# A change to a kernel

A Trainium2 kernel in raw Bass. Each change is traced through the code before it is run; then its result is given, and at the end why.

## The inputs

The reference program's inputs, by name, type and shape:

~~~text
x: float32 [3125, 256]
src: int32 [100000]
dst: int32 [100000]
edge_type_8: int32 [100000]
edge_weight: float32 [100000]
node_vec: float32 [3125]
L0_gnn_W1: float32 [256, 128]
L0_gnn_b1: float32 [128]
L0_gnn_W2: float32 [128, 64]
L0_gnn_b2: float32 [64]
L0_gnn_W3: float32 [64, 128]
L0_gnn_b3: float32 [128]
L0_gnn_W4: float32 [128, 256]
L0_gnn_b4: float32 [256]
L1_gnn_gat_w: float32 [256, 256]
L1_gnn_gat_a_src: float32 [4, 64]
L1_gnn_gat_a_tgt: float32 [4, 64]
L1_gnn_gat_b: float32 [256]
L1_gnn_ln_local_g: float32 [256]
L1_gnn_ln_local_b: float32 [256]
L1_gnn_ln_global_g: float32 [256]
L1_gnn_ln_global_b: float32 [256]
L1_gnn_ln2_g: float32 [256]
L1_gnn_ln2_b: float32 [256]
L1_gnn_in_proj_w: float32 [512, 256]
L1_gnn_conv_w: float32 [256, 4]
L1_gnn_conv_b: float32 [256]
L1_gnn_x_proj_w: float32 [48, 256]
L1_gnn_dt_proj_w: float32 [256, 16]
L1_gnn_dt_proj_b: float32 [256]
L1_gnn_A_log: float32 [256, 16]
L1_gnn_D_param: float32 [256]
L1_gnn_out_proj_w: float32 [256, 256]
L1_gnn_wl: float32 [256, 256]
L1_gnn_wg: float32 [256, 256]
L1_gnn_ff1_w: float32 [512, 256]
L1_gnn_ff1_b: float32 [512]
L1_gnn_ff2_w: float32 [256, 512]
L1_gnn_ff2_b: float32 [256]
L2_gnn_weights: float32 [3, 8, 256, 256]
L2_gnn_roots: float32 [3, 256, 256]
L2_gnn_biases: float32 [3, 256]
L3_gnn_W: float32 [256, 128]
L3_gnn_attn_l: float32 [2, 64]
L3_gnn_attn_r: float32 [2, 64]
L3_gnn_gat_bias: float32 [128]
L3_gnn_lin_W: float32 [128, 256]
L3_gnn_lin_b: float32 [256]
~~~

## The kernel

This version passes the check below. Parts that the changes do not touch are left out, as marked.

~~~python
from contextlib import ExitStack
import concourse.bass as bass
from concourse import mybir
F32, BF16, F16, I32 = mybir.dt.float32, mybir.dt.bfloat16, mybir.dt.float16, mybir.dt.int32
ALU, ACT, AX = mybir.AluOpType, mybir.ActivationFunctionType, mybir.AxisListType
P = 128
N = 3125
D = 256
T = -(-N // P)
NP = T * P
E = 100000
C = -(-E // P)
CT = -(-C // P)
G_SUM = 4
PAD = NP - 1
HALF = NP // 2
REL = 8
BANK = 512
BANKS = [(b, min(b + BANK, NP)) for b in range(0, NP, BANK)]
NEG = -2.0 ** 100
EPS = 1e-5
J = 800
NJ = NP // J
GD = 16
NG = NP // GD
PER = P // GD
# ... lines 27 to 33 stand in the diff
NP0 = P // GP
FAR_OFF = 20000.0
class Shared:
    pass
class Tick:
    def __init__(self, sem, eng=None):
        self.sem, self.eng, self.n, self.i, self.per, self.base = sem, eng, 0, None, 0, 0
    def loop(self, i, per):
        self.base, self.n, self.i, self.per = self.n, 0, i, per
    def end(self, turns):
        assert self.n == self.per, (self.n, self.per)
        self.n, self.i = self.base + turns * self.per, None
    def value(self):
        return self.n if self.i is None else self.i * self.per + (self.base + self.n)
    def __call__(self, ins):
        ins.then_inc(self.sem, 1)
        self.n += 1
        self.eng.wait_ge(self.sem, self.value())
class Phase:
    def __init__(self, nc, name):
        self.nc, self.name, self.ctx = nc, name, ExitStack()
    def __enter__(self):
        self.ctx.__enter__()
        return self
    def __exit__(self, *e):
        return self.ctx.__exit__(*e)
    def sb(self, name, shape, dt=F32):
        return self.ctx.enter_context(self.nc.sbuf_tensor(f"{self.name}_{name}", shape, dt))
    def ps(self, name, shape, dt=F32):
        return self.ctx.enter_context(self.nc.psum_tensor(f"{self.name}_{name}", shape, dt))
    def sem(self, name):
        return self.ctx.enter_context(self.nc.semaphore(f"{self.name}_{name}"))
    def sems(self, *names):
        return [self.sem(n) for n in names]
    def pool_sems(self, g, n):
        return [g.pool_sems.pop(0) for _ in range(n)]
    def block(self):
        return self.ctx.enter_context(self.nc.Block())
def constants(nc, g):
    with Phase(nc, "const") as ph:
        s_fill, s_sel = ph.sems("fill", "sel")
        num = ph.sb("num", [P, NP], I32)
        off = ph.sb("off", [P, NG], I32)
        base = ph.sb("base", [P, T], I32)
        lanes = ph.sb("lanes", [P, P, Q], I32)
        s_iota, s_cast = ph.sems("iota", "cast")
        block = ph.block()
        @block.gpsimd
        def _(pool):
            nc.gpsimd.memset(g.ident[:, :], 1.0).then_inc(s_fill, 1)
            nc.gpsimd.memset(g.ones[:, :], 1.0)
            nc.gpsimd.memset(g.ones16[:, :], 1.0)
            nc.gpsimd.memset(g.zeros[:, :], 0.0)
            pool.wait_ge(s_fill, 1)
            nc.gpsimd.affine_select(out=g.ident[:, :], in_=g.ident[:, :], compare_op=ALU.is_equal, fill=0.0,
                                    base=0, pattern=[[-1, P]], channel_multiplier=1).then_inc(s_sel, 1)
            pool.wait_ge(s_sel, 1)
            nc.gpsimd.tensor_copy(g.ident16[:, :], g.ident[:, :])
            nc.gpsimd.iota(num[:, :], [[1, NP]], base=-HALF, channel_multiplier=0).then_inc(s_iota, 1)
            nc.gpsimd.iota(off[:, :], [[1, NG]], base=0, channel_multiplier=0).then_inc(s_iota, 1)
            nc.gpsimd.iota(base[:, :], [[P, T]], base=-HALF, channel_multiplier=0).then_inc(s_iota, 1)
            nc.gpsimd.iota(lanes[:, :, :], [[1, P], [0, Q]], base=0, channel_multiplier=0).then_inc(s_iota, 1)
        @block.vector
        def _(dve):
            dve.wait_ge(s_iota, 4)
            nc.vector.tensor_copy(g.tile_base[:, :], base[:, :]).then_inc(s_cast, 1)
            nc.vector.tensor_copy(g.lanes[:, :, :], lanes[:, :, :]).then_inc(s_cast, 1)
            nc.vector.tensor_copy(g.numbers[:, :], num[:, :]).then_inc(s_cast, 1)
            nc.vector.tensor_copy(g.group_number[:, :], off[:, :]).then_inc(s_cast, 1)
def edge_tables(nc, g, src, dst, kind):
    full = E // P
    tail = E - full * P
    R = CT - 1
    H = NG // 2
    W = CT * P
    with Phase(nc, "edge") as ph:
# ... lines 110 to 117 left out
        cnum = ph.sb("cnum", [H, C])
        cnumi = ph.sb("cnumi", [H, C], I32)
        hit = ph.sb("hit", [H, C])
        low = ph.sb("low", [H, C])
        tmp = ph.sb("tmp", [H, C])
# ... lines 123 to 130 left out
        turns, rounds = ph.sb("turns", [1, 1]), ph.sb("rounds", [1, 1])
# ... lines 132 to 139 left out
        def _(pool):
            nc.gpsimd.memset(raw[:, :, R, :], PAD).then_inc(s_fill, 1)
            nc.gpsimd.iota(cnumi[:, :], [[1, C]], base=0, channel_multiplier=0).then_inc(s_io, 1)
# ... lines 143 to 183 left out
        def _(dve):
# ... lines 185 to 204 left out
            nc.vector.tensor_copy(g.key_group[:, 0:C], bits[:, 3, 0:C])
            nc.vector.memset(g.key_group[:, C:], -1.0)
# ... lines 207 to 213 left out
            nc.vector.tensor_copy(g.fine_group[:, 0:C], fine[:, 3, 0:C])
            nc.vector.memset(g.fine_group[:, C:], -1.0)
# ... lines 216 to 219 left out
            for h in range(3):
                v(nc.vector.tensor_scalar(tmp[:, :], row[:, 0, 0:C], edge0[:, h, 1:2], None, ALU.is_lt))
                v(nc.vector.scalar_tensor_tensor(hit[:, :], row[:, 1, 0:C], edge0[:, h, 0:1], tmp[:, :], ALU.is_ge, ALU.mult))
# ... lines 223 to 228 left out
            first, count, ones = (work[:, k, :] for k in range(3))
# ... lines 230 to 239 left out
            v(nc.vector.tensor_scalar(first, flat[:, 0, :], 1e6, float(C - 1), ALU.add, ALU.min))
            nc.vector.tensor_tensor(count, flat[:, 1, :], first, ALU.subtract)
            v(nc.vector.tensor_scalar(first_t, low_t, 1e6, float(C - 1), ALU.add, ALU.min))
            v(nc.vector.tensor_scalar(last_t, upto_t, 1.0, None, ALU.subtract))
            whole(count, Q)
            for x in (first_t, last_t):
                v(nc.vector.tensor_scalar(x, x, 1.0 / G_SUM, 0.5 / G_SUM - 0.5, ALU.mult, ALU.add))
# ... lines 247 to 251 left out
            v(nc.vector.scalar_tensor_tensor(same_t[:, 2:], wide_t[:, 1:T - 1], float(LEAST), same_t[:, 2:], ALU.is_ge, ALU.mult))
# ... lines 253 to 255 left out
            v(nc.vector.tensor_scalar(steps_t, steps_t, float(LEAST), None, ALU.max))
            v(nc.vector.memset(steps_t[:, 0:1], 0.0))
            v(nc.vector.tensor_reduce(turns[:, :], steps_t, AX.X, ALU.add))
            v(nc.vector.tensor_copy(rounds[:, :], turns[:, :]))
            whole(rounds[:, :], SLOTS)
            nc.vector.tensor_copy(g.turns[:, :], rounds[:, :])
            v(nc.vector.scalar_tensor_tensor(turns[:, :], rounds[:, :], float(SLOTS), turns[:, :], ALU.mult, ALU.subtract))
            v(nc.vector.tensor_tensor(steps_t[:, T - 1:T], steps_t[:, T - 1:T], turns[:, :], ALU.add))
            for k, what in enumerate((first, count)):
                nc.vector.tensor_copy(g.groups[:, :, k, :], what[:, 0:NG].rearrange("o (t q) -> o t q", q=PER))
                nc.vector.tensor_copy(g.fine_groups[:, :, k, :], what[:, NG:NG + NP0].rearrange("o (t q) -> o t q", q=PER))
            nc.vector.tensor_scalar(g.spans[:, 0:T, 0], first_t, float(G_SUM), None, ALU.mult)
            nc.vector.tensor_copy(g.spans[:, 0:T, 1], steps_t)
            v(nc.vector.tensor_scalar(wide_t, first_t, 1.0, 0.0, ALU.subtract, ALU.max))
            nc.vector.tensor_scalar(g.spans[:, 0:T, 2], wide_t, float(G_SUM), None, ALU.mult)
            nc.vector.tensor_scalar(g.spans[:, 0:T - 1, 3], first_t[:, 1:T], float(G_SUM), None, ALU.mult)
# ... lines 272 to 276 left out
def span_of(nc, eng, g, t, table):
    why = "made by edge_tables within these bounds"
    eng.reg_load(table, g.spans[0:1, bass.ds(t, 1), :].rearrange("o t k -> o (t k)"))
    first, count, shared, after = (eng.snap(r) for r in table)
    chunk = lambda c: nc.s_assert_within(c, 0, CT * P - G_SUM, skip_runtime_bounds_check_because=why)
    return (chunk(first), nc.s_assert_within(count, LEAST, -(-C // G_SUM) + SLOTS - 1, skip_runtime_bounds_check_because=why),
            chunk(shared), chunk(after))
def step_start(nc, chunk):
    return nc.s_assert_within(chunk, 0, CT * P - G_SUM, skip_runtime_bounds_check_because="spans end near C")
def adjacency(nc, g):
    with Phase(nc, "adj") as ph:
# ... lines 288 to 309 left out
        def tiles(eng, step):
            step(0, 0, 0)
            with eng.Fori(0, T // 2, 1) as i:
# ... lines 313 to 315 left out
        def _(dve):
# ... lines 317 to 324 left out
            with dve.Fori(0, T, 1) as t:
                dve.reg_load(table, g.groups[0:1, bass.ds(t, 1), :, :].rearrange("o t k q -> o (t k q)"))
                for k in range(PER):
                    first, count = group_of(nc, dve, table, k)
                    with dve.Fori(0, count, 1) as j:
                        c = step_start(nc, first + j * Q)
# ... lines 331 to 361 left out
        def _(pe):
# ... lines 363 to 369 left out
            def group(n, k):
                _, count = group_of(nc, pe, table, k)
# ... lines 372 to 374 left out
                with pe.Fori(0, count, 1) as j:
# ... lines 376 to 398 left out
            def step(t, u, i):
                after = not isinstance(t, int)
                pe.reg_load(table, g.groups[0:1, bass.ds(t, 1), :, :].rearrange("o t k q -> o (t k q)"))
                for k in range(PER):
                    group(t * PER + k, k)
                    if after and 1 <= k <= NBK:
                        turn(t - 1, 1 - u, k - 1)
                    if after and k == NBK + 1:
# ... lines 407 to 416 left out
        def _(act):
# ... lines 418 to 425 left out
            def step(t, u, i):
                after = not isinstance(t, int)
                for k in range(PER):
# ... lines 429 to 433 left out
                    if after and 1 <= k <= NBK:
# ... lines 435 to 437 left out
                if after:
# ... lines 439 to 486 left out
def first_counts(nc, g, firsts):
    whole, below = firsts.whole, firsts.below
    with Phase(nc, "cnt") as ph:
# ... lines 490 to 503 left out
        def _(dve):
# ... lines 505 to 512 left out
            with dve.Fori(0, tiles, 1) as t:
                dve.reg_load(table, g.fine_groups[0:1, bass.ds(t, 1), :, :].rearrange("o t k q -> o (t k q)"))
                for k in range(PER):
                    first, count = group_of(nc, dve, table, k)
                    with dve.Fori(0, count, 1) as j:
                        c = step_start(nc, first + j * Q)
# ... lines 519 to 536 left out
        def _(pe):
# ... lines 538 to 550 left out
            def group(n, k):
                _, count = group_of(nc, pe, table, k)
# ... lines 553 to 555 left out
                with pe.Fori(0, count, 1) as j:
# ... lines 557 to 566 left out
            def step(t, after):
                pe.reg_load(table, g.fine_groups[0:1, bass.ds(t, 1), :, :].rearrange("o t k q -> o (t k q)"))
                for k in range(PER):
                    group(t * PER + k, k)
                    if after or k:
# ... lines 572 to 577 left out
        def _(act):
# ... lines 579 to 594 left out
            def step(t, after):
                for k in range(PER):
                    n = t * PER + k
                    counted(n, k)
                    if after or k:
# ... lines 600 to 604 left out
class Weights:
    def __init__(self, nc, name, ph, g, loads, turns=()):
        self.nc, self.g, self.loads, self.turns = nc, g, loads, turns
        self.blocks = []
        for n, (w, out) in enumerate(turns):
# ... lines 610 to 613 left out
        self.raw = [ph.sb(f"{name}_raw{n}", [min(P, w.shape[0]), -(-w.shape[0] // P), w.shape[1]]) for n, (w, _) in enumerate(turns)]
# ... lines 615 to 617 left out
    def load(self, sp):
        for (w, _), r in zip(self.turns, self.raw):
# ... lines 620 to 625 left out
    def turn(self, pe):
        pe.wait_ge(self.s_raw, 16 * len(self.turns))
# ... lines 628 to 632 left out
    def copy(self, act):
        for b, (n, o, no, k, ni) in enumerate(self.blocks):
            act.wait_ge(self.s_t, b + 1)
            self.nc.scalar.copy(self.turns[n][1][0:ni, k // P, o:o + no], self.tp[b % 2][0:ni, 0:no]).then_inc(self.s_c, 1)
def project(nc, name, g, x, weights, width, store, scale=None, extra=None, ones_at=None):
# ... lines 638 to 640 left out
    with Phase(nc, name) as ph:
# ... lines 642 to 651 left out
        def turns(eng, step):
            with eng.Fori(0, T // 2, 1) as i:
# ... lines 654 to 657 left out
        def _(sp):
# ... lines 659 to 664 left out
            turns(sp, step)
# ... lines 666 to 690 left out
        def _(act):
# ... lines 692 to 694 left out
            turns(act, step)
        @block.vector
        def _(dve):
# ... lines 698 to 716 left out
            turns(dve, step)
        @block.gpsimd
        def _(pool):
# ... lines 720 to 723 left out
            turns(pool, step)
            pool.wait_ge(s_st[0], (T - T // 2) * 16 * nst)
            pool.wait_ge(s_st[1], (T // 2) * 16 * nst)
def aggregate(nc, name, g, F, y, out, beside=None, y_dram=None):
    U = 5
    W = 3 * F
    with Phase(nc, name) as ph:
# ... lines 731 to 740 left out
        def strips_of(eng, i):
            return (eng.value_load(g.strips_before[0:1, 1:2], min_val=1, max_val=2),
                    eng.value_load(g.strips_before[0:1, bass.ds(i, 1)], min_val=0, max_val=2 * T))
        @block.sync
        def _(sp):
            if y_dram is not None:
                sp.dma_start(y[:, :, :], nodes(y_dram)).then_inc(s_y, 16)
            with sp.Fori(0, T // U, 1) as i:
                count, before = strips_of(sp, i)
                for u in range(U):
                    with sp.Fori(0, count, 1) as q:
# ... lines 752 to 756 left out
        def _(pe):
# ... lines 758 to 761 left out
            with pe.Fori(0, T // U, 1) as i:
                count, before = strips_of(pe, i)
                for u in range(U):
# ... lines 765 to 767 left out
                    with pe.Fori(0, count, 1) as q:
# ... lines 769 to 836 left out
    def act(self, nc, act, x, before=None):
# ... lines 838 to 853 left out
def load_x(nc, g, x, x_dram, firsts):
    with Phase(nc, "loadx") as ph:
# ... lines 856 to 865 left out
        def _(dve):
            nc.vector.memset(none[:, :], 0.0).then_inc(s_z, 1)
            trips = dve.value_load(g.low_tiles[0:1, 0:1], min_val=1, max_val=T)
# ... lines 869 to 884 left out
        def _(pe):
            trips = pe.value_load(g.low_tiles[0:1, 0:1], min_val=1, max_val=T)
# ... lines 887 to 893 left out
        def _(act):
            trips = act.value_load(g.low_tiles[0:1, 0:1], min_val=1, max_val=T)
# ... lines 896 to 1078 left out
        self.before = ph.sb("before", [P, NP], BF16)
# ... lines 1080 to 1165 left out
def attention(nc, name, g, H, pr_dram, scores, agg_dram, by_target, floor=None, side=None):
    with Phase(nc, name) as top:
# ... lines 1168 to 1244 left out
        with Phase(nc, f"{name}x") as ph:
# ... lines 1246 to 1268 left out
            def columns(eng, i, k):
                j, hp = place(i, k)
                return (j * J if isinstance(j, int) else eng.snap(j * J)), hp
            def rounds(eng, step, i, k, some):
# ... lines 1273 to 1278 left out
                with eng.Fori(some[0], some[-1] + 1, 1) as r:
# ... lines 1280 to 1374 left out
            def _(act):
# ... lines 1376 to 1414 left out
                first = range(1)
                rounds(act, step, 0, 0, first)
                with act.Fori(0, NB // 2 - 1, 1) as i:
                    for k in range(2):
# ... lines 1419 to 1421 left out
                        rounds(act, step, i + k, 1 - k, first)
# ... lines 1423 to 1426 left out
                rounds(act, step, NB // 2 - 1, 1, first)
# ... lines 1428 to 1457 left out
def heads_to_nodes(nc, name, g, H, agg_dram, out, floor=None):
    with Phase(nc, name) as ph:
# ... lines 1460 to 1465 left out
        def turns(eng, step):
            with eng.Fori(0, T // 2, 1) as i:
# ... lines 1468 to 1471 left out
        def _(sp):
# ... lines 1473 to 1478 left out
            turns(sp, step)
        @block.tensor
        def _(pe):
# ... lines 1482 to 1488 left out
            turns(pe, step)
        @block.vector
        def _(dve):
# ... lines 1492 to 1505 left out
            turns(dve, step)
# ... lines 1507 to 1594 left out
def local_branch(nc, g, early, late, x_dram, gat_w, a_src, a_tgt, gat_b, gain, shift, hl_dram, raw_dram, z_dram):
# ... lines 1596 to 1598 left out
    weights, inT = (out for _, out in early.turns)
# ... lines 1600 to 1681 left out
def banked_products(nc, ph, name, block, jobs, evict):
# ... lines 1683 to 1695 left out
    def _(act):
        for q, (n, a, b) in enumerate(todo):
            act.wait_ge(s_mm, q + 1)
            evict(n, a, b, mm[q % 4][0:jobs[n][0], 0:b - a]).then_inc(s_ev, 1)
class MambaWeights:
    def __init__(self, nc, g, ph, conv_w, conv_b, x_w, dt_w, dt_b, A_log, D_par, out_w):
        S, R, K = 16, 16, 4
# ... lines 1703 to 1716 left out
    S, R, K = 16, 16, 4
# ... lines 1718 to 2156 left out
def residual_norm(nc, name, x_dram, h_dram, x_out, gain=None, shift=None, beside=None):
    with Phase(nc, name) as ph:
# ... lines 2159 to 2192 left out
        if beside and beside.turns:
# ... lines 2194 to 2217 left out
def relational_stack(nc, g, before, x_dram, weights, roots, biases, h):
    L = 3
    tables = [nc.dram_tensor(f"rel_table{n}", (REL * NP, PIECES * D), BF16).ap() for n in range(2)]
# ... lines 2221 to 2223 left out
    with Phase(nc, "rel") as top:
# ... lines 2225 to 2231 left out
        for n in range(L):
            if n < L - 1:
                gather_sum(nc, f"rel{n}s", g, tables[n % 2], own,
                           then=(lambda w, n=n: pieces(w, n + 1), bias[:, n + 1, :], tables[(n + 1) % 2]))
            else:
                gather_sum(nc, f"rel{n}s", g, tables[n % 2], own, out=h)
def gather_sum(nc, name, g, table, own, out=None, then=None):
    B, R = G_SUM, SLOTS
    WIDE = (REL + 1) * D
    NC = REL // 2
    with Phase(nc, name) as ph:
# ... lines 2243 to 2252 left out
        if then:
            load_weights, next_bias, next_table = then
# ... lines 2255 to 2258 left out
            both = ph.ps("both", [P, BANK])
# ... lines 2260 to 2274 left out
        def _(sp):
            if then:
# ... lines 2277 to 2279 left out
            turns = turns_of(sp, g)
            with sp.Fori(0, turns, 1) as i:
                for u in range(R):
                    sp.wait_ge(s_in[u], (i + 1) * (16 * B))
                    sp.sem_inc(s_landed, 1)
        @block.gpsimd
        def _(pool):
            turns = turns_of(pool, g)
            with pool.Fori(0, turns, 1) as i:
                for u in range(R):
                    pool.wait_ge(s_at, i * R + (u + 1))
                    pool.wait_ge(s_used, i * R + (u + 1))
                    pool.sem_inc(g.waited, 1)
                    for k in range(B):
                        n = u * B + k
                        pool.indirect_dma_start(rows[k][:, u, :], None, table,
                                                bass.IndirectOffsetOnAxis(ap=at[:, n:n + 1], axis=0)).then_inc(s_in[u], 16)
        @block.vector
        def _(dve):
            dve.sem_inc(s_res, 1)
            table = [dve.alloc_register(f"{name}_span{k}") for k in range(4)]
            rows_in, seen = dve.alloc_register(f"{name}_rows_in"), dve.alloc_register(f"{name}_seen")
            dve.reg_mov(rows_in, 0)
            dve.reg_mov(seen, 0)
            most = (T + 1) * (-(-C // B) + R)
            def numbers(chunk):
                q = dve.snap(rows_in, min_val=0, max_val=most)
                slot = dve.snap(q % R)
                dve.wait_ge(s_landed, q + 1)
                nc.vector.tensor_copy(at[:, bass.ds(dve.snap(slot * B), B)], g.rows[:, bass.ds(chunk, B)]).then_inc(s_at, 1)
                dve.reg_alu(rows_in, rows_in, 1, ALU.add)
            def targets(chunk, base):
                v = dve.snap(seen, min_val=0, max_val=most)
                slot = dve.snap(v % R)
                dve.wait_ge(s_seen, v + 1)
                mine = lane[:, bass.ds(slot, 1), :]
                nc.vector.tensor_scalar(mine.rearrange("p a q -> p (a q)"), g.dsts[:, bass.ds(chunk, B)],
                                        base, None, ALU.subtract).then_inc(s_lane, 1)
                dve.wait_ge(s_lane, v + 1)
                nc.vector.tensor_tensor(hot[:, bass.ds(slot, 1), :, :].rearrange("p a n q -> p (a n) q"), g.lanes[:, :, :],
                                        mine.to_broadcast([P, P, B]), ALU.is_equal).then_inc(s_hot, 1)
                dve.reg_alu(seen, seen, 1, ALU.add)
            def edges(t, first, j):
                numbers(step_start(nc, first + (j + 1) * B))
                targets(step_start(nc, first + j * B), g.tile_base[:, bass.ds(t, 1)])
            def evict(t, u, i):
                if isinstance(t, int) and t == 0:
                    if not then:
                        dve.wait_ge(s_st[u], 16)
                    dve.sem_inc(s_part, 1)
                    nc.vector.tensor_copy(res[u][:, :], own_of(0)).then_inc(s_res, 1)
                    return
                dve.wait_ge(s_sum, t + 1)
                if then:
                    dve.wait_ge(s_tp, t + 1)
                else:
                    dve.wait_ge(s_st[u], (i + 1) * 16)
                nc.vector.tensor_tensor(res[u][:, :], acc[u][:, 0:D], own_of(t), ALU.add).then_inc(s_part, 1)
                dve.wait_ge(s_part, t + 1)
                nc.vector.tensor_tensor(res[u][:, :], res[u][:, :], acc[u][:, D:2 * D], ALU.add).then_inc(s_res, 1)
            def keep(t):
                dve.wait_ge(s_root, t + 1)
                dve.wait_ge(s_res, t + 2)
                nc.vector.tensor_tensor(own_of(t), mo[:, :], next_bias, ALU.add).then_inc(s_own, 1)
            def remainders(t, u):
                for n in range(NC):
                    dve.wait_ge(s_hi, t * NC + (n + 1))
                    nc.vector.tensor_tensor(rest[n][:, :, :], product(n), prod[u][:, pair(n), 0, :], ALU.subtract).then_inc(s_rest, 1)
            def lowest(t, u):
                for n in range(NC):
                    dve.wait_ge(s_mid, t * NC + (n + 1))
                    nc.vector.tensor_tensor(prod[u][:, pair(n), 2, :], rest[n][:, :, :], prod[u][:, pair(n), 1, :],
                                            ALU.subtract).then_inc(s_low, 1)
            def step(t, u, i, second):
                first, count, shared, after = span_of(nc, dve, g, t, table)
                if isinstance(t, int) and t == 1:
                    numbers(first)
# ... lines 2357 to 2373 stand in the diff
                targets(step_start(nc, first + last * B), g.tile_base[:, bass.ds(t, 1)])
            step(1, 1, 0, False)
            with dve.Fori(0, T // 2 - 1, 1) as i:
                step(2 * i + 2, 0, i, True)
                step(2 * i + 3, 1, i + 1, True)
            step(T - 1, 0, T // 2 - 1, True)
            if then:
                remainders(T - 2, 1)
                keep(T - 2)
            evict(T - 1, 0, T // 2)
            if then:
                lowest(T - 2, 1)
                keep(T - 1)
                dve.wait_ge(s_low, (T - 1) * NC)
                remainders(T - 1, 0)
                lowest(T - 1, 0)
                dve.wait_ge(s_own, T + 1)
                folded(nc, dve, own, dense, s_dsum, s_fold)
        @block.tensor
        def _(pe):
            pe.sem_inc(s_used, R - 1)
            pe.sem_inc(s_seen, R)
            if then:
                pe.sem_inc(s_tp, 1)
                pe.sem_inc(s_own, 1)
                pe.sem_inc(s_rest, NC)
                pe.sem_inc(s_dense, 2)
                passes = passes_of(pe, g)
                nc.tensor.matmul(dense[:, :], g.zeros[:, 0:P], g.zeros[:, :], start=True, stop=False)
            pe.sem_inc(s_sum, 1)
            table = [pe.alloc_register(f"{name}_span{k}") for k in range(4)]
            rows_in, seen = pe.alloc_register(f"{name}_rows_in"), pe.alloc_register(f"{name}_seen")
            pe.reg_mov(rows_in, 0)
            pe.reg_mov(seen, 0)
            most = (T + 1) * (-(-C // B) + R)
            def operands(hot_slot, row_slot):
                of_row = lambda k: rows[k][:, bass.ds(row_slot, 1), :].rearrange("p a d -> p (a d)")
                hots = [hot[:, bass.ds(hot_slot, 1), :, k].rearrange("p a n -> p (a n)") for k in range(B)]
                most_two = [of_row(k)[:, 0:2 * D] for k in range(B)]
                least = [of_row(k)[:, 2 * D:3 * D] for k in range(B)]
                for k in range(B):
                    nc.tensor.lower_ap(most_two[k])
                for k in range(B):
                    nc.tensor.lower_ap(least[k])
                for k in range(B):
                    nc.tensor.lower_ap(hots[k], for_matmul_weights=True)
                return hots, most_two, least
            def visit(a, of_visit, fresh, ends, after=None):
                hots, most_two, least = of_visit
                for k in range(B):
                    one = nc.tensor.matmul(acc[a][:, :], hots[k], most_two[k], start=fresh and k == 0, stop=False)
                    if k == 0 and ends:
                        one.then_inc(s_used, 1)
                    last = nc.tensor.matmul(acc[a][:, D:2 * D], hots[k], least[k], start=False, stop=False)
                    if k == B - 1:
                        last.then_inc(s_seen, 1)
                    if after:
                        after(k)
                pe.reg_alu(seen, seen, 1, ALU.add)
            def again(a):
                v = pe.snap(seen, min_val=0, max_val=most)
                hot_slot = pe.snap(v % R)
                q = pe.snap(rows_in, min_val=0, max_val=most)
                row_slot = pe.snap((q + (R - 1)) % R)
                of_visit = operands(hot_slot, row_slot)
                pe.wait_ge(s_hot, v + 1)
                visit(a, of_visit, True, False)
            def add(a, fresh=False, after=None):
                v = pe.snap(seen, min_val=0, max_val=most)
                hot_slot = pe.snap(v % R)
                q = pe.snap(rows_in, min_val=0, max_val=most)
                row_slot = pe.snap(q % R)
                of_visit = operands(hot_slot, row_slot)
                pe.wait_ge(s_hot, v + 1)
                pe.wait_ge(s_landed, q + (R + 1))
                visit(a, of_visit, fresh, True, after)
                pe.reg_alu(rows_in, rows_in, 1, ALU.add)
            def end(a):
                nc.tensor.matmul(acc[a][:, 0:1], g.zeros[:, 0:P], g.zeros[:, 0:1], start=False, stop=True).then_inc(s_sum, 1)
            def turn(t, u):
                pe.wait_ge(s_res, t + 2)
                if not isinstance(t, int):
                    pe.wait_ge(s_turn, t)
                for k in range(2):
                    last = nc.tensor.transpose(tp[:, k * P:(k + 1) * P], res[u][:, k * P:(k + 1) * P], g.ident[:, :])
                last.then_inc(s_tp, 1)
            def root(t):
                pe.wait_ge(s_turn, t + 1)
                pe.wait_ge(s_own, t + 1)
                for k in range(2):
                    last = nc.tensor.matmul(mo[:, :], turned[:, k, :], w[:, k, REL * D:], start=k == 0, stop=k == 1)
                last.then_inc(s_root, 1)
            def half(t, n, k):
                if k == 0:
                    pe.wait_ge(s_rest, t * NC + (n + 1))
                ins = nc.tensor.matmul(mm[n][:, :], turned[:, k, :], w[:, k, n * BANK:(n + 1) * BANK], start=k == 0, stop=k == 1)
                if k == 1:
                    ins.then_inc(s_mm, 1)
            if then:
                pe.wait_ge(s_w, (REL + 1) * 16)
            def first_sum(t, u):
                dense_sum(nc, pe, g, t, u, passes, prod, cnt, dense, s_low, s_cnt, s_dense)
            def step(t, u, second):
                _, count, _, _ = span_of(nc, pe, g, t, table)
                fresh = isinstance(t, int) and t == 1
                if not fresh:
                    again(u)
                if not then:
                    add(u, fresh)
                    with pe.Fori(1, count, 1) as j:
                        add(u)
                    end(u)
                    return
                def turning(k):
                    if k == 0:
                        turn(t - 1, 1 - u)
                def early(k):
                    if k == 0:
                        root(t - 1)
# ... lines 2493 to 2507 stand in the diff
                step(2 * i + 3, 1, True)
            step(T - 1, 0, True)
            if then:
                turn(T - 1, 0)
                root(T - 1)
                for n in range(NC):
                    half(T - 1, n, 0)
                    half(T - 1, n, 1)
                first_sum(T - 2, 1)
                first_sum(T - 1, 0)
                nc.tensor.matmul(dense[:, 0:1], g.zeros[:, 0:P], g.zeros[:, 0:1], start=False, stop=True).then_inc(s_dsum, 1)
        @block.scalar
        def _(act):
            for u in range(2):
                act.sem_inc(s_st[u], 16)
            def top(t, u, i):
                act.wait_ge(s_tp, t + 2)
                nc.scalar.activation(turned[:, :, :].rearrange("p k n -> p (k n)"), tp[:, :], ACT.Relu).then_inc(s_turn, 1)
                act.wait_ge(s_st[u], (i + 1) * 16)
                counts_in(act, g, t, cnt[u], s_cnt[u], s_dense)
                for n in range(NC):
                    act.wait_ge(s_mm, t * NC + (n + 1))
                    nc.scalar.copy(prod[u][:, pair(n), 0, :], product(n)).then_inc(s_hi, 1)
            def middle(t, u):
                for n in range(NC):
                    act.wait_ge(s_rest, t * NC + (n + 1 + NC))
                    nc.scalar.copy(prod[u][:, pair(n), 1, :], rest[n][:, :, :]).then_inc(s_mid, 1)
            def store(t, u):
                a = t * P if isinstance(t, int) else act.snap(t * P)
                if then:
                    act.wait_ge(s_low, t * NC + NC)
                    act.sem_inc(g.waited, 1)
                    act.dma_start(node_rows(next_table)[bass.ds(a, P), :],
                                  prod[u][:, :, :, :].rearrange("p r k d -> p (r k d)")).then_inc(s_st[u], 16)
                else:
                    act.wait_ge(s_res, t + 2)
                    nc.scalar.activation(res[u][:, :], res[u][:, :], ACT.Sigmoid).then_inc(s_act, 1)
                    act.wait_ge(s_act, t + 1)
                    act.sem_inc(g.waited, 1)
                    act.dma_start(out[bass.ds(a, P), :], res[u][:, :]).then_inc(s_st[u], 16)
            def step(t, u, i, second):
                if not then:
                    store(t - 1, 1 - u)
                    return
                if second:
                    middle(t - 2, u)
                top(t - 1, 1 - u, i)
                if second:
                    store(t - 2, u)
            step(1, 1, 0, False)
            with act.Fori(0, T // 2 - 1, 1) as i:
                step(2 * i + 2, 0, i, True)
                step(2 * i + 3, 1, i + 1, True)
            step(T - 1, 0, T // 2 - 1, True)
            if then:
                middle(T - 2, 1)
                top(T - 1, 0, T // 2)
                store(T - 2, 1)
                middle(T - 1, 0)
            store(T - 1, 0)
            act.wait_ge(s_st[0], (T - T // 2 + 1) * 16)
            act.wait_ge(s_st[1], (T // 2 + 1) * 16)
def last_attention(nc, g, before, x_dram, W, a_l, a_r, bias, lin_w, lin_b, out):
    H = 2
    F = H * 64
    pr_dram = nc.dram_tensor("last_rows", (NP, H * 65 + 2 * H), F32).ap()
    agg_dram = nc.dram_tensor("last_agg", (H, 65, NP), F32).ap()
    h_dram = nc.dram_tensor("last_h", (NP, D), F32).ap()
    with Phase(nc, "las") as top:
        scores = top.sb("scores", [P, T, 2 * H])
        with Phase(nc, "lasw") as ph:
            weights = ph.sb("weights", [P, 2, F + 2 * H])
            WT = ph.sb("WT", [P, 1, D])
            before(Weights(nc, "las", ph, g, [(weights[:, :, 0:F], W.rearrange("(k p) n -> p k n", p=P))], [(W, WT)]))
            g.clear()
# ... lines 2583 to 2644 left out
def group_of(nc, eng, table, k):
    why = "made by edge_tables within these bounds"
    first, count = (eng.snap(r) for r in (table[k], table[PER + k]))
    return (nc.s_assert_within(first, 0, C - 1, skip_runtime_bounds_check_because=why),
            nc.s_assert_within(count, 1, -(-C // Q), skip_runtime_bounds_check_because=why))
def visits_of(eng, done):
    return eng.snap(done, min_val=0, max_val=NG * -(-C // Q))
def node_rows(table):
    return table.rearrange("(n r) d -> n (r d)", r=REL)
def first_table(nc, name, g, x_dram, w, bias, own, table):
    NC = REL // 2
    with Phase(nc, name) as ph:
# ... lines 2657 to 2674 left out
        def turns(eng, step):
            with eng.Fori(0, T // 2, 1) as i:
# ... lines 2677 to 2680 left out
        def _(sp):
# ... lines 2682 to 2687 left out
            turns(sp, step)
        @block.tensor
        def _(pe):
# ... lines 2691 to 2710 left out
            def first_sum(t, u):
                dense_sum(nc, pe, g, t, u, passes, prod, cnt, dense, s_low, s_cnt, s_dense)
# ... lines 2713 to 2718 left out
            with pe.Fori(0, T // 2 - 1, 1) as i:
                turn(2 * i + 2, i + 1, 0)
                multiply(2 * i + 1, 1)
                first_sum(2 * i, 0)
                turn(2 * i + 3, i + 1, 1)
                multiply(2 * i + 2, 0)
                first_sum(2 * i + 1, 1)
            turn(T - 1, T // 2, 0)
            multiply(T - 2, 1)
            first_sum(T - 3, 0)
            multiply(T - 1, 0)
            first_sum(T - 2, 1)
            first_sum(T - 1, 0)
            nc.tensor.matmul(dense[:, 0:1], g.zeros[:, 0:P], g.zeros[:, 0:1], start=False, stop=True).then_inc(s_dsum, 1)
        @block.scalar
        def _(act):
            def turned_in(t, u):
                act.wait_ge(s_tp, t + 3)
                nc.scalar.copy(turned[u][:, :, :].rearrange("p k n -> p (k n)"), tp[u][:, :]).then_inc(s_turn, 1)
            def step(t, i, u):
                if not isinstance(t, int):
                    turned_in(t + 1, 1 - u)
                act.wait_ge(s_pst[u], i * 16)
                counts_in(act, g, t, cnt[u], s_cnt[u], s_dense)
                for n in range(NC):
                    act.wait_ge(s_mm, t * NC + (n + 1))
                    nc.scalar.copy(prod[u][:, pair(n), 0, :], product(n)).then_inc(s_hi, 1)
                for n in range(NC):
                    act.wait_ge(s_rest, t * NC + (n + 1 + NC))
                    nc.scalar.copy(prod[u][:, pair(n), 1, :], rest[n][:, :, :]).then_inc(s_mid, 1)
            turned_in(0, 0)
            turns(act, step)
        @block.vector
        def _(dve):
            def step(t, i, u):
                dve.wait_ge(s_root, t + 1)
                nc.vector.tensor_tensor(own[:, bass.ds(t, 1), :].rearrange("p a d -> p (a d)"), mo[:, :], bias, ALU.add).then_inc(s_own, 1)
                for n in range(NC):
                    dve.wait_ge(s_hi, t * NC + (n + 1))
                    dve.wait_ge(s_low, t * NC)
                    nc.vector.tensor_tensor(rest[n][:, :, :], product(n), prod[u][:, pair(n), 0, :], ALU.subtract).then_inc(s_rest, 1)
                for n in range(NC):
                    dve.wait_ge(s_mid, t * NC + (n + 1))
                    nc.vector.tensor_tensor(prod[u][:, pair(n), 2, :], rest[n][:, :, :], prod[u][:, pair(n), 1, :],
                                            ALU.subtract).then_inc(s_low, 1)
            turns(dve, step)
            dve.wait_ge(s_own, T + 1)
            folded(nc, dve, own, dense, s_dsum, s_fold)
        @block.gpsimd
        def _(pool):
            def step(t, i, u):
                pool.wait_ge(s_low, t * NC + NC)
                pool.dma_start(node_rows(table)[bass.ds(t * P, P), :],
                               prod[u][:, :, :, :].rearrange("p r k d -> p (r k d)")).then_inc(s_pst[u], 16)
            turns(pool, step)
            pool.wait_ge(s_pst[0], (T - T // 2) * 16)
            pool.wait_ge(s_pst[1], (T // 2) * 16)
def passes_of(pe, g):
    return pe.value_load(g.strips_before[0:1, 1:2], min_val=1, max_val=2)
def counts_in(act, g, t, to, s_cnt, s_dense):
    act.wait_ge(s_dense, t + 1)
    act.sem_inc(g.waited, 1)
    at = t if isinstance(t, int) else act.snap(t)
    act.dma_start(to[:, :, :], g.firsts[bass.ds(at, 1), :, :, :].rearrange("t p k x -> p (t k) x")).then_inc(s_cnt, 16)
def dense_sum(nc, pe, g, t, u, passes, prod, cnt, dense, s_low, s_cnt, s_dense):
    half = t // 2 if isinstance(t, int) else pe.snap((t - u) // 2)
    pe.wait_ge(s_low, t * (REL // 2) + REL // 2)
    pe.wait_ge(s_cnt[u], half * 16 + 16)
    pe.sem_inc(g.waited, 1)
    with pe.Fori(0, passes, 1) as k:
        for r in range(REL):
            to = cnt[u][:, bass.ds(k, 1), r * P:(r + 1) * P].rearrange("p k d -> p (k d)")
            nc.tensor.matmul(dense[:, :], to, prod[u][:, r, 0:2, :].rearrange("p k d -> p (k d)"), start=False, stop=False)
            nc.tensor.matmul(dense[:, D:2 * D], to, prod[u][:, r, 2, :], start=False, stop=False)
    nc.tensor.matmul(dense[:, 0:1], g.zeros[:, 0:P], g.zeros[:, 0:1], start=False, stop=False).then_inc(s_dense, 1)
def folded(nc, dve, own, dense, s_dsum, s_fold):
    mine = own[:, 0:1, :].rearrange("p a d -> p (a d)")
    dve.wait_ge(s_dsum, 1)
    nc.vector.tensor_tensor(mine, mine, dense[:, 0:D], ALU.add).then_inc(s_fold, 1)
# ... lines 2798 to 2804 stand in the diff
        g = Shared()
        def sb(name, shape, dt=F32):
            return ctx.enter_context(nc.sbuf_tensor(f"g_{name}", shape, dt))
        def dram(name, shape, dt=F32):
            return nc.dram_tensor(name, shape, dt).ap()
        g.ident = sb("ident", [P, P])
        g.ones = sb("ones", [P, P])
        g.zeros = sb("zeros", [P, BANK], BF16)
        g.numbers = sb("numbers", [P, NP], F16)
        g.ones16 = sb("ones16", [P, 1], BF16)
        g.group_number = sb("group_number", [P, NG])
        g.key_lo = sb("key_lo", [P, CT * P], F16)
        g.key_hi = sb("key_hi", [P, CT * P], F16)
        g.key_group = sb("key_group", [P, CT * P], F16)
        g.groups = sb("groups", [1, T, 2, PER], I32)
        g.fine_groups = sb("fine_groups", [1, NP0 // PER, 2, PER], I32)
        g.fine_hi = sb("fine_hi", [P, CT * P], F16)
        g.fine_group = sb("fine_group", [P, CT * P], F16)
        g.tile_base = sb("tile_base", [P, T])
        g.lanes = sb("lanes", [P, P, Q], F16)
        g.low_tiles = sb("low_tiles", [1, 1], I32)
        g.outdeg = sb("outdeg", [P, T])
        g.dsts = sb("dsts", [P, CT * P], F16)
        g.rows = sb("rows", [P, CT * P], I32)
        g.spans = sb("spans", [1, T, 4], I32)
        g.share_base = sb("share_base", [P, T])
        g.turns = sb("turns", [1, 1], I32)
        g.ident16 = sb("ident16", [P, P], BF16)
        g.strips_before = sb("strips_before", [1, 32], I32)
        g.indeg = sb("indeg", [P, T])
        g.dinv = sb("dinv", [P, T])
        g.rank = sb("rank", [P, T], I32)
        g.adj = dram("adj", (NP, NP))
        g.strips = dram("strips", (2 * NP, NP), BF16)
        g.absent = dram("absent", (NP, NP), BF16)
        g.firsts = dram("firsts", (T, P, 2, REL * P), BF16)
        xs = [dram(f"x{n}", (NP, D)) for n in range(4)]
        raw, silu_z = dram("in_raw", (2, P, NP)), dram("in_silu_z", (2, P, NP))
        hl, ym = dram("h_local", (NP, D)), dram("y_sorted", (NP, D))
        g.waited = ctx.enter_context(nc.semaphore("waited"))
        g.pool_sems = [ctx.enter_context(nc.semaphore(f"pool_dma{n}")) for n in range(36)]
        def clear():
            free = nc.free_semaphores
            nc.all_engine_barrier(sems_to_clear=range(min(free), max(free) + 1))
        g.clear = clear
        def stage(f, *args):
            f(nc, g, *args)
            clear()
        def graph(nc, g):
            constants(nc, g)
            edge_tables(nc, g, src, dst, kind)
            adjacency(nc, g)
        with Phase(nc, "mam") as mam:
            own = MambaWeights(nc, g, mam, *ssm[1:])
            with Phase(nc, "local") as loc:
                gat_w, in_w = local[0], ssm[0]
                early = Weights(nc, "loc", loc, g, [], [(gat_w, loc.sb("weights", [P, 2, 4 * 66])), (in_w, loc.sb("inT", [P, 2, 2 * D]))])
                with Phase(nc, "rank") as rank:
                    ranking = Ranking(nc, g, rank, noise)
                    graph(nc, g)
                    top = rank.ctx.enter_context(Phase(nc, "gcn"))
                    ready = gcn_tensors(top)
                    with Phase(nc, "firsts") as ph:
                        firsts = Firsts(nc, g, ph)
                        first_counts(nc, g, firsts)
                        load_x(nc, g, x, xs[0], firsts)
                        ranking.keys()
                        gcn_weights(nc, g, ready, firsts, *gcn)
                    gcn_stack(nc, g, xs[0], ranking, early, top, *ready, xs[1])
                clear()
                stage(local_branch, early, own.early, xs[1], *local, hl, raw, silu_z)
            stage(mamba, own, raw, silu_z, ym)
        rh = dram("rel_h", (NP, D))
        stage(relational_stack, lambda w: mixed_branches(nc, g, xs[1], hl, ym, *mix, xs[2], w), xs[2], *rel, rh)
        last_attention(nc, g, lambda w: residual_norm(nc, "reln", xs[2], rh, xs[3], beside=w), xs[3], *last, out)
_FIRST = ['x', 'src', 'dst', 'edge_type_8', 'node_vec']
# ... lines 2881 to 2886 left out
def kernel(**inputs):
# ... lines 2888 to 2900 left out
    first = given(_FIRST)
    rest = [given(names) for names in (_GCN, _LOCAL, _SSM, _MIX, _REL, _LAST)]
    out = nc.dram_tensor("out", (N, D), F32, kind="ExternalOutput").ap()
    program(nc, *first, *rest, out)
    r = _run(nc, [arrays], core_ids=[0])
    return r.results[0]["out"]
~~~

## The check

Each version is built for the chip and then run in the instruction-level simulator with its race detector on. The run must end, and the outputs must be finite and agree with the reference within bounds. A version can fail by a data race, a semaphore race, a deadlock, NaN or inf, wrong values, a read of memory that it has not written, or a refusal by the build. The simulator fills memory that was never written with NaN and refuses most reads of bytes that still belong to an earlier tile.

## Change 1, to the kernel above

~~~diff
--- before.py
+++ after.py
@@ -27,7 +27,7 @@
 W16 = T * GD
 RING = 4
 Q = 4
-LEAST = 5
+LEAST = 4
 SLOTS = 4
 PIECES = 3
 GP = 2
@@ -2357,17 +2357,14 @@
                 else:
                     targets(shared, g.share_base[:, bass.ds(t, 1)])
                 edges(t, first, 0)
+                evict(t - 1, 1 - u, i)
+                edges(t, first, 1)
                 if then and second:
                     remainders(t - 2, u)
-                edges(t, first, 1)
-                if then and second:
                     keep(t - 2)
-                edges(t, first, 2)
-                evict(t - 1, 1 - u, i)
-                if then and second:
                     lowest(t - 2, u)
                 last = dve.snap(count - 1)
-                with dve.Fori(3, last, 1) as j:
+                with dve.Fori(2, last, 1) as j:
                     edges(t, first, j)
                 if not isinstance(t, int) or t < T - 1:
                     numbers(after)
@@ -2493,15 +2490,14 @@
                     half(t - 1, k // 2, k % 2)
                 def late(k):
                     half(t - 1, 2 + k // 2, k % 2)
-                add(u, fresh)
-                add(u, after=turning)
+                add(u, fresh, turning)
                 add(u, after=early)
                 add(u, after=late)
-                with pe.Fori(4, count, 1) as j:
+                if second:
+                    first_sum(t - 2, u)
+                with pe.Fori(3, count, 1) as j:
                     add(u)
                 end(u)
-                if second:
-                    first_sum(t - 2, u)
             step(1, 1, False)
             with pe.Fori(0, T // 2 - 1, 1) as i:
                 step(2 * i + 2, 0, True)
@@ -2798,7 +2794,7 @@
     dve.wait_ge(s_fold, 1)
     nc.vector.tensor_tensor(mine, mine, dense[:, D:2 * D], ALU.add)
 def turns_of(eng, g):
-    return eng.value_load(g.turns[0:1, 0:1], min_val=T * LEAST // SLOTS, max_val=(T * (-(-C // G_SUM) + 1) + SLOTS) // SLOTS)
+    return eng.value_load(g.turns[0:1, 0:1], min_val=(T - 1) * LEAST // SLOTS, max_val=(T * (-(-C // G_SUM) + 1) + SLOTS) // SLOTS)
 def program(nc, x, src, dst, kind, noise, gcn, local, ssm, mix, rel, last, out):
     ctx = ExitStack()
     with ctx:
~~~

### Trace

1. Hunks.
- Hunk 1: `LEAST` 5 to 4. It sets the floor of `steps_t`, the `same_t` test and the lower bound of `count` in `span_of`.
- Hunk 2 (DVE `step`): the order becomes `edges(0)`, `evict(t-1)`, `edges(1)`, `remainders`, `keep`, `lowest` of t-2, loop from 2. It touches `res`, `acc`, `rest`, `prod`, `own`, `mo`, and `s_sum`, `s_tp`, `s_res`, `s_hi`, `s_mid`, `s_low`, `s_rest`.
- Hunk 3 (PE `step`): `turning` moves to the first `add`, `early` to the second, `late` to the third. `first_sum(t-2)` moves before the loop, which starts at 3.
- Hunk 4: `min_val` of `turns` becomes (T-1)·LEAST//SLOTS.

2. Counts. T = 25, C = 782, NC = 4, R = B = 4. With `steps_t[:, 0:1]` zero, turns ≥ 24·4 = 96 and rounds ≥ 24 = `min_val`. DVE `targets` calls with `first`: 2 + (count-3) + 1 = count. PE adds: 3 + (count-3) = count. At count = 4, DVE runs `Fori(2,3)` and PE runs `Fori(3,4)`, one trip each. The counts agree.

3. Ring rules. Number `numbers` calls by q and visits by v.
- `numbers(q)` waits `s_landed` ≥ q+1. PE `add` q waits `s_landed` ≥ q+5, so the wait values imply an initial credit of 4 (that line is left out). `numbers(q)` then needs gather q-4 landed.
- Gather n waits `s_at` ≥ n+1 and `s_used` ≥ n+1. With the credit of 3, it needs the first matmul of add n-3.
- `targets` v waits `s_seen` ≥ v+1 with a credit of 4, so it needs visit v-4 complete.

Let Q0 be the first row of tile t. DVE issues shared `targets`, `numbers(Q0+1)`, `targets` for add0, `evict(t-1)`, `numbers(Q0+2)`, `targets` for add1, `remainders`/`keep`/`lowest`(t-2), `numbers(Q0+3)`, `targets` for add2.

4. Does the earlier `evict`/`turn` pair close a cycle? At t = 2, `evict(1)` waits `s_sum` ≥ 2. That is the credit plus `end` of step 1, which needs, of DVE, only work from step 1. It also waits `s_tp` ≥ 2, the credit plus `turn(0)` from step 1. PE `turn(1)`, inside add0 of step 2, waits `s_res` ≥ 3: credit, `evict(0)`, `evict(1)`. `evict(1)` needs nothing from PE step 2. `turn(1)` also involves `s_turn` ≥ 1 from `top(0)`, already done. At t = 1, `evict(0)` follows `edges(1,first,0)` and has no wait when `then` holds, and `turn(0)` waits `s_res` ≥ 2, which it supplies. No cycle here.

5. Is there a cycle through `early`, `late` and ACT? Take t = 2.
- PE add1 needs the hot from `edges(1)`, which DVE issues before `remainders(0)`.
- `root(1)` waits `s_turn` ≥ 2 from `top(1)`. ACT runs `middle(0)` first, waiting `s_rest` ≥ 5..8, which `remainders(0)` supplies.
- `remainders(0)` waits `s_hi` ≥ 1..4 from `top(0)`, which needs `s_mm` 1..4 from PE step 1.
- `root(1)` waits `s_own` ≥ 2, the credit plus `keep(0)`. `keep(0)` needs `s_root` ≥ 1 and `s_res` ≥ 2, both from step 1.
- `half(1,n,0)` waits `s_rest` ≥ 5+n, met by `remainders(0)`.
- `lowest(0)` waits `s_mid` 1..4 from `middle(0)`, which precedes `top(1)`.
- DVE then issues `targets` for add2, after `numbers(Q0+3)`, which needs gather Q0-1, long landed.
- add2 needs gather Q0+2, meaning `numbers(Q0+2)` and add Q0-1.

These waits resolve in an earlier step or within step 2, and no cycle appears.

6. `first_sum(t-2)` placed earlier. `dense_sum` waits `s_low` ≥ 4(t-2)+4, from `lowest(t-2)`, which DVE issued before add2's `targets`. It waits `s_cnt[u]` from `counts_in` in `top(t-2)` of ACT's previous step. `counts_in(t-1)` waits `s_dense` ≥ t. With the credit of 2, that needs `first_sum(t-3)`, run in PE step t-1. Overwriting of `prod[u]` by `top(t)`: its copies wait `s_mm` from `half(t)` in PE step t+1, after `first_sum(t-2)`. In addition, the completion is waited for directly: `counts_in(t)` waits `s_dense` ≥ t+1, which is the closing matmul of `first_sum(t-2)`. That wait orders those reads.

7. Neighbours on DVE: `rest[n]`. `lowest(t-3)` reads `rest[n]`, and `remainders(t-2)` writes it in the next step. This is a same-engine write after read. `remainders` waits only `s_hi`, whereas the tail has `dve.wait_ge(s_low, (T - 1) * NC)` and `first_table` has `dve.wait_ge(s_low, t * NC)`, so the author guards such pairs. The question is whether a semaphore chain still orders them.
- In the old order, PE `end(u)` of step t-1 preceded `first_sum(t-3)`.
- New chain: `lowest(t-3)` incs `s_low`, PE waits for `s_low` ≥ 4(t-3)+4 in `first_sum(t-3)` during step t-1, `end` then incs `s_sum`, and `evict(t-1)` waits `s_sum` ≥ t. `remainders(t-2)` comes after that on DVE.

All four `lowest` reads are covered by this chain. ACT's read of `rest` in `middle(t-3)` is covered because `lowest(t-3)` waited `s_mid`. Within one step, `lowest(t-2)` reads `rest` written by `remainders(t-2)`. It waits `s_mid`, and `middle` waited `s_rest` for each n, so the read is ordered.

8. Is `acc[u]` reused before it is read? `evict(t-2)` reads `acc[u]` in DVE step t-1. `again(u)` of step t restarts the bank with `start=True` after waiting `s_hot` for a later DVE instruction. The stronger chain is that `turn(t-2)` in PE step t-1 waits `s_res` ≥ t, the last read of `acc[u]`, and it precedes `again`. In the variant without `then`, there is no `turn`. `evict(t-2)` precedes the `targets` whose `s_hot` is waited. Those `targets` increment `s_lane` and `s_hot` after it on the in-order DVE queue, now with more instructions in between than before. PE's wait on that `s_hot` covers it.

9. `res[u]` and `own`. `evict(t-1)` writes `res[1-u]`, last read by `turn(t-3)`. It waits `s_tp` ≥ t, which includes `turn(t-2)`. It now runs before `keep(t-2)`, but reads `own_of(t-1)`, a different row, written in the previous phase. `keep(t-2)` overwrites `own_of(t-2)` after `s_res` ≥ t. Without `then`, `evict` waits `s_st[u]` from `store(t-3)`, which depends only on earlier `s_res`.

10. PSUM banks. `both` is one [P, 512] bank, and the lines binding `tp` and `mo` are left out. The waits are tested as if they share it.
- `turn(t-1)` writes `tp` in PE add0 of step t. `keep(t-2)` reads `mo` in DVE step t, now after `evict(t-1)`.
- In the old order `keep(t-2)` preceded `evict(t-1)`, so `s_res` ordered it before `turn(t-1)`.
- Now `turn(t-1)` waits only `s_res` ≥ t+1 and `s_turn` ≥ t-1, and `keep(t-2)` waits `s_root` ≥ t-1 and `s_res` ≥ t. Neither orders the pair.
- ACT's Relu read of `tp` in `top(t-1)` waits `s_tp` ≥ t+1 and follows `middle(t-2)`. That follows `remainders(t-2)`, and `keep(t-2)` runs right after `remainders`, so ACT and DVE reads can overlap.

The Trainium skill, "PSUM — Partial Sum Buffer", states that two engines on one bank and quadrant collide even at disjoint columns, reads included. The sizes point to sharing. `tp` is written at `k * P` for k < 2, so it has 256 columns, and `mo` has D = 256 columns: 512 in total, the width of `both`, allocated under `if then`. The bank total is `acc` 2 + `mm` 4 + `dense` 1 = 7, leaving exactly one bank of 8 for `tp` and `mo`. The printed shapes therefore force them to share.

11. Weighing. No deadlock, count error or unwritten read appeared. The reorder leaves DVE's read of `mo` in `keep(0)` unordered against PE's transposes into `tp` in `turn(1)` and ACT's read in `top(1)`, all in one PSUM bank. This first occurs at step t = 2 of `rel0s`. The forecast is a PSUM bank conflict reported as a data race.

Verdict before the run: it fails with a data race (chance of passing: 17 in 100).

### Result

The version failed with a data race.

~~~text
PsumBankConflict: PSUM bank conflict (core 0): DVE READ(rel0s_both) and the earlier PE WRITE(rel0s_both) both use PSUM bank 2, partitions 0-31, and nothing orders them: the earlier instruction is PE instruction #9537 and engine DVE is only synchronized with PE instructions through #9525.
Prior Instruction I-18374 :  PE Matmult out=[dt.float32@rel0s_both_set+128:[[512, 128], [1, 128]]] in=[dt.float32@g_ident_set:[[128, 128], [1, 128]], dt.float32@rel0s_res1_set+128:[[256, 128], [1, 128]]] start_tensor_calc=True stop_tensor_calc=True is_transpose=True tile_size=(128, 128) tile_position=(0, 0)  update:S[rel0s_tp]++1
Current Instruction I-17125 : DVE TensorTensor out=[dt.float32@rel_own_set:R[DVE_tmp_17130][[6400, 128], [1, 256]]] in=[dt.float32@rel0s_both_set+256:[[512, 128], [1, 256]], dt.float32@rel_bias_set+256:[[768, 128], [1, 256]]] op=AluOpType.add  update:S[rel0s_own]++1
~~~

## Trying a fix

Step 10 of the trace found this fault: DVE I-17125 is `keep(t - 2)` reading `mo` in `rel0s_both`; PE #9537 is `turn(t - 1)`, while DVE is synchronized only through PE #9525. A repair must finish the `mo` read before the `s_res` increment that releases `turn`.

~~~diff
--- before.py
+++ after.py
@@ -2358,9 +2358,10 @@
                     targets(shared, g.share_base[:, bass.ds(t, 1)])
                 edges(t, first, 0)
+                if then and second:
+                    keep(t - 2)
                 evict(t - 1, 1 - u, i)
                 edges(t, first, 1)
                 if then and second:
                     remainders(t - 2, u)
-                    keep(t - 2)
                     lowest(t - 2, u)
                 last = dve.snap(count - 1)
~~~

`keep(t - 2)` now precedes `evict(t - 1)`, whose `s_res` increment `turn(t - 1)` awaits; `top(t - 1)` follows through `s_tp`. Its waits need `root(t - 2)` and `evict(t - 2)`, both in step t - 1, so no cycle appears. The tail already keeps this order. Counts and space are unchanged. The remaining risk is a second fault hidden by the first, perhaps around `rest` or the earlier `first_sum`, but their semaphore chains appear closed. Chance of passing: 85 in 100.

The patched version passed the check.

The run confirms that `keep(t - 2)` ahead of `evict(t - 1)` passes; the patched version was not run on a chip. The patch cures the fault and keeps every other line of the change. It gives up only the later place of `keep`, behind `remainders`: its `root(t - 2)` already precedes the `end` that `evict` awaits. The "must" of the try is too strict: moving `root`'s wait on `s_own` into `turn` looks sufficient too, untried, since `turn(t - 1)` would then wait for the increment of `keep(t - 2)` itself.

## Why change 1 failed

The rule is in the message and in the Trainium skill, "PSUM — Partial Sum Buffer": two engines on one bank and quadrant need ordering, even at disjoint columns. In the original kernel `keep` preceded `evict` on the DVE queue, so `s_res` covered it.

By the same page, overlapping accesses on a chip raise `PSUM_COLLISION` and mostly corrupt the read (not run).

The trace in hindsight. Step 10 decided it, naming the reported pair and the lost order through `s_res`.

Step 10 inferred the binding of `tp` and `mo` to `both` from shapes and a bank count, with the lines that bind them and the allocations of `acc`, `mm` and `dense` left out, so its claim that the printed shapes force the sharing went too far. The message confirms that they share it: the transpose writes at +128 and `keep` reads at +256. Step 3's credit of 4 on `s_landed` also rested on a left-out line.

The second overlap of step 10, ACT's read of `tp` against `keep`, was not reported. The patched version lacks it, because `top(t - 1)` waits `s_tp` ≥ t+1, which follows `turn(t - 1)` and so follows `keep(t - 2)`.

To carry over. When one engine's instructions are reordered in raw Bass, list each PSUM access that moves behind an increment another engine waits on, or ahead of a wait, and check it against the other engines' accesses to the same bank and quadrant, including differently named views at disjoint columns.
